# A change to a kernel

A Trainium2 kernel in raw Bass. Each change is traced through the code before it is run; then its result is given, and at the end why.

## The inputs

From the reference program:

~~~python
kernel_name = 'mk_seq_preln_d2_jaxref_r8_0a0efd'
~~~

The reference program's inputs, by name, type and shape:

~~~text
L0_attn_x: float32 [8, 256, 128]
L0_attn_qkv_w: float32 [384, 128]
L0_attn_qkv_b: float32 [384]
L0_attn_out_w: float32 [128, 128]
L0_attn_out_b: float32 [128]
L0_attn_decay_alpha: float32 [16]
L0_ffn_weight: float32 [128, 128]
L0_ffn_aux_weight1: float32 [128, 128]
L0_ffn_aux_weight2: float32 [128, 128]
L0_ffn_bias: float32 [128]
L1_attn_W_q: float32 [128, 128]
L1_attn_W_k: float32 [128, 128]
L1_attn_W_v: float32 [128, 128]
L1_attn_W_o: float32 [128, 128]
L1_attn_W_down_kv: float32 [128, 32]
L1_attn_W_up_k: float32 [32, 128]
L1_attn_W_up_v: float32 [32, 128]
L1_ffn_k0: bool [256, 512]
L1_ffn_k1: bool [512, 512]
L1_ffn_k2: bool [512, 128]
L1_ffn_s0: float32 []
L1_ffn_s1: float32 []
L1_ffn_s2: float32 []
~~~

## The kernel

This version passes the check below. Parts that the changes do not touch are left out, as marked.

~~~python
from contextlib import ExitStack
import concourse.bass as bass
from concourse import mybir
F32 = mybir.dt.float32
F16 = mybir.dt.float16
I32 = mybir.dt.int32
U32 = mybir.dt.uint32
U8 = mybir.dt.uint8
ACT = mybir.ActivationFunctionType
ALU = mybir.AluOpType
P = 128
B, T, D = 8, 256, 128
H, HD = 16, 8
ITEMS = 2 * B
HEADS = ITEMS * H
QT = T // P
HALF = H // 2
FEAT = 512
EPS = 1e-5
LAMBDA = 0.01
NEG_BIG = -3.0e38
SCALE = (HD ** -0.5, D ** -0.5)
PART_ROWS = 2 * HD
# ... lines 24 to 28 left out
SHARED = {"qk": 7, "acc": 7, "att": 7, "proj": 7, "xn": 7, "v": 6, "ft": 6, "f0": 6, "out": 6,
          "h0": 6, "h1": 6, "h2": 6, "h3": 7}
ENDING = {15: {"acc": 4, "att": 0, "proj": 1, "ft": 4, "h0": 6, "h1": 7, "h2": 4, "h3": 6, "out": 7},
          14: {"h2": 1, "h3": 2, "out": 3}}
SLOTS = {
    "qk": (2, 2), "v": (3, 3), "xn": (14, 14), "stats0": (2, 2), "stats1": (3, 3), "mean": (4, 4), "norm": (10, 10),
    "hi": (4, 4), "low": (4, 4), "pool_norm": (8, 8), "pool_ffn": (0, 0), "bias": (12, 12),
    "acc_out": (6, 6), "acc": (8, 8), "acc_out0": (8, 8), "acc_out1": (8, 8), "acc_out2": (9, 9), "att": (10, 10),
    "proj": (12, 12), "f_stats0": (13, 13), "f_stats1": (14, 14), "f_mean": (15, 15), "f_norm": (1, 1),
    "ft": (4, 4), "f0": (6, 6), "f0_add": (8, 8), "low_in": (5, 5), "h0": (7, 7), "low0": (8, 8), "h1": (11, 11),
    "low1": (12, 12), "h2_out": (1, 1), "low2": (2, 2), "h3_out": (6, 6), "low3": (7, 7), "out": (10, 10),
}
ORDER = [HALF * r + 2 * j + e for r in range(2) for e in range(2) for j in range(4)]
def layer_of(item):
    return item // B
def has(item):
    return 0 <= item < ITEMS
def has0(item):
# ... lines 47 to 54 stand in the diff
    with ExitStack() as ctx:
        program(nc, ctx, a)
def program(nc, ctx, a):
    def sb(name, shape, dt=F32):
        return ctx.enter_context(nc.sbuf_tensor(name, shape, dt))
    def sem(name):
        return ctx.enter_context(nc.semaphore(name))
    def need(eng, semaphore, value):
        if value > 0:
            eng.wait_ge(semaphore, value)
    x_sb = sb("x_sb", [P, B * QT, D])
    ident = sb("ident", [P, P])
    w0_raw = sb("w0_raw", [P, 4, D])
# ... lines 68 to 72 left out
    bias0_rows = sb("bias0_rows", [3, D])
    bias0_cols = sb("bias0_cols", [P, 3])
# ... lines 75 to 84 left out
    w0_t = sb("w0_t", [P, 4, D])
# ... lines 86 to 88 left out
    wa_t = sb("wa_t", [P, D])
    w_eff = sb("w_eff", [P, 3, D])
    bias_row = sb("bias_row", [1, D])
    bias_bc = sb("bias_bc", [P, D])
    bq_s = sb("bq_s", [P, 2])
    ones_row = sb("ones_row", [1, P])
    eps_c = sb("eps_c", [P, QT])
    mhalf = sb("mhalf", [P, QT])
# ... lines 97 to 102 stand in the diff
    toe_abs = sb("toe_abs", [P, 3 * P])
    adist = sb("adist", [P, H, 3 * P])
    decay = sb("decay", [P, 3 * P])
    w_ff0 = sb("w_ff0", [P, FEAT], F16)
    w_ff1 = sb("w_ff1", [P, 4, FEAT], F16)
    w_ff2 = sb("w_ff2", [P, 4, D], F16)
    stack = sb("stack", [P, 2, 2, H, T], F16)
    vpad = sb("vpad", [P, 2, QT, H, 32])
    scored = sb("scored", [P, RING, QT, T])
    probs = sb("probs", [P, RING, QT, T])
# ... lines 113 to 115 left out
    xf = sb("xf", [P, 2, T])
    parts = sb("parts", [P, 2, 2, T], F16)
    stats = sb("stats", [P, QT, 6])
    mv = sb("mv", [P, QT, 2])
    vpe = sb("vpe", [P, 2 * QT])
    negmean = sb("negmean", [P, QT])
    rstd = sb("rstd", [P, QT])
    xn = sb("xn", [P, QT, D])
    xn_t = sb("xn_t", [P, 4, T])
    acc_sb = sb("acc_sb", [P, 2 * T])
    rden = sb("rden", [P, 4, 8])
    att = sb("att", [P, QT, D])
    att_t = sb("att_t", [P, T])
# ... lines 129 to 134 left out
    fxn_t = sb("fxn_t", [P, T])
    fth = sb("fth", [P, T])
    fx16 = sb("fx16", [P, 2, T], F16)
    fr = sb("fr", [P, 2, 2 * T])
    fh = sb("fh", [P, 2, 2, 4, T], F16)
    outb = sb("outb", [P, 2, T])
    bank = [ctx.enter_context(nc.psum_tensor(f"bank{i}", [P, 512], F32)) for i in range(8)]
    ps_score, ps_acc = bank[0:2], bank[ACC_BANK]
    dqk = [nc.dram_tensor(f"dqk{p}", [2, 4, HD, H, T], F16, kind="Internal").ap() for p in range(2)]
    x_d = a["L0_attn_x"].rearrange("b (t p) d -> p (b t) d", p=P)
    out_d = a["out"].rearrange("b (t p) d -> p (b t) d", p=P)
    ld_x0 = sem("ld_x0")
# ... lines 147 to 152 stand in the diff
    ld_bf = sem("ld_bf")
    ld_s = sem("ld_s")
    ld_alpha = sem("ld_alpha")
    bf_zero = sem("bf_zero")
    id_ready = sem("id_ready")
    iota_ready = sem("iota_ready")
    const_ready = sem("const_ready")
    stack_clear = [sem("stack_clear0"), sem("stack_clear1")]
    vpad_zero = sem("vpad_zero")
    w0_ps = sem("w0_ps")
    w0_sb = sem("w0_sb")
    bq_ready = sem("bq_ready")
    wkv_ready = sem("wkv_ready")
    wp_ps = sem("wp_ps")
    wp_sb = sem("wp_sb")
    brow_ready = sem("brow_ready")
    dve_setup = sem("dve_setup")
# ... lines 170 to 176 stand in the diff
    s2_ready = sem("s2_ready")
    wff_ready = sem("wff_ready")
    ln_stats = sem("ln_stats")
    ln_rstd = sem("ln_rstd")
    ln_xn = sem("ln_xn")
    xnt_ps = sem("xnt_ps")
# ... lines 183 to 191 stand in the diff
    score_ps = sem("score_ps")
    max_ready = sem("max_ready")
    shifted = sem("shifted")
    turned = sem("turned")
    probs_ready = sem("probs_ready")
    pv_done = sem("pv_done")
    acc_ready = sem("acc_ready")
    acct_ps = sem("acct_ps")
# ... lines 200 to 221 left out
    def x_item(item):
        b = item % B
        return x_sb[:, b * QT:(b + 1) * QT, :]
    proj = ((w0_t[:, 0, :], w0_t[:, 1, :], w0_t[:, 2, :], w0_t[:, 3, :]),
            (w1_raw[:, 0, :], w_eff[:, 0, :], w_eff[:, 1, :], w1_raw[:, 3, :]))
    last_reader = {}
    def bank_free(pe, bank_index):
        if bank_index in last_reader:
            pe.wait_ge(*last_reader[bank_index])
    def pe_weights(pe, step):
        b = (6, 7, 6)[step]
        ps = bank[b]
        if step == 0:
            pe.wait_ge(wkv_ready, 1)
            bank_free(pe, b)
            pe.transpose(ps[:, 0:D], wkv[:, :], ident[:, :])
            pe.transpose(ps[:, D:2 * D], ffn0_raw[:, 0, :], ident[:, :])
            mm = pe.matmul(ps[0:1, 2 * D:3 * D], bias0_cols[:, 2:3], w0_t[:, 3, :], start=True, stop=True)
        elif step == 1:
            pe.wait_ge(wp_sb, 1)
            bank_free(pe, b)
            pe.matmul(ps[0:32, 0:D], down_raw[:, :], wt2[:, 0, :], start=True, stop=True)
            pe.matmul(ps[:, D:2 * D], ffn0_raw[:, 1, :], wt2[:, 1, :], start=True, stop=True)
            pe.wait_ge(brow_ready, 1)
            mm = pe.matmul(ps[:, 2 * D:3 * D], ones_row[:, :], bias_row[:, :], start=True, stop=True)
        else:
            pe.wait_ge(wp_sb, 2)
            pe.matmul(ps[:, 0:D], down_t[:, :], up_raw[:, 0, :], start=True, stop=True)
            pe.matmul(ps[:, D:2 * D], down_t[:, :], up_raw[:, 1, :], start=True, stop=True)
            mm = pe.matmul(ps[:, 2 * D:3 * D], wa_t[:, :], ffn0_raw[:, 2, :], start=True, stop=True)
        mm.then_inc(wp_ps, 1)
        last_reader[b] = (wp_sb, step + 1)
    def act_weights(act, step):
        ps = bank[(6, 7, 6)[step]]
        act.wait_ge(wp_ps, step + 1)
        if step == 0:
            cp = act.activation(wt2[:, :, :].rearrange("p n d -> p (n d)"), ps[:, 0:2 * D], ACT.Copy)
        elif step == 1:
            act.activation(down_t[:, :], ps[0:32, 0:D], ACT.Copy)
            act.activation(wa_t[:, :], ps[:, D:2 * D], ACT.Copy)
            cp = act.activation(bias_bc[:, :], ps[:, 2 * D:3 * D], ACT.Copy)
        else:
            cp = act.activation(w_eff[:, :, :].rearrange("p n d -> p (n d)"), ps[:, 0:3 * D], ACT.Copy)
# ... lines 265 to 275 stand in the diff
                           stack[0:K_SCORE, par, 1, h, :], start=True, stop=True)
        mm.then_inc(score_ps, 1)
    def pe_turn(pe, c):
        pe.wait_ge(shifted, c + 1)
        need(pe, probs_ready, c + 1 - len(TURN_BANKS))
        out, r = turn_bank(c), c % RING
        for t in range(QT):
            pe.matmul(out[:, :].rearrange("p (k t q) -> p t k q", k=QT, t=QT)[:, t, :, :],
# ... lines 284 to 286 left out
        for k in range(QT):
            for t in range(QT):
                mm = pe.matmul(out[:, k * T + t * P:k * T + (t + 1) * P], scored[:, r, t, k * P:(k + 1) * P],
                               ident[:, :], start=False, stop=True, is_transpose=True, skip_group_check=True)
        mm.then_inc(turned, 1)
    def pe_pv(pe, it, g):
        pe.wait_ge(probs_ready, H * it + 4 * g + 4)
        if g == 0:
            need(pe, acc_ready, it)
            pe.wait_ge(v_sb, it + 1)
        r, e = g // 2, g % 2
        for t in range(QT):
            for j in range(4):
                mm = pe.matmul(ps_acc[32 * j:32 * j + 32, r * T:(r + 1) * T],
                               vpad[:, it % 2, t, HALF * r + 2 * j + e, :], probs[:, (4 * g + j) % RING, t, :],
                               start=(e == 0 and t == 0), stop=(e == 1 and t == 1))
        mm.then_inc(pv_done, 1)
    def pe_transpose_pair(pe, b, src):
        for t in range(QT):
            mm = pe.transpose(bank[b][:, t * P:(t + 1) * P], src[:, t, :], ident[:, :])
        return mm
    def pe_hidden(pe, it, g, tiles):
# ... lines 309 to 316 left out
        for j in tiles:
# ... lines 318 to 320 left out
            for n, (w, v) in enumerate(terms):
                mm = pe.matmul(bank[b][:, j * T:(j + 1) * T], w, v, start=(n == 0), stop=(n == len(terms) - 1))
        if tiles[-1] == 1:
            mm.then_inc(h_ps, 1)
            last_reader[b] = (h_sb, 4 * n1 + g + 1)
    def pe_qk(pe, it):
        b = bank_of("qk", it)
        pe.wait_ge(xnt_sb, it + 1)
        bank_free(pe, b)
        for w in range(2):
# ... lines 331 to 337 stand in the diff
        return mm
    def pe_v(pe, it):
        b = bank_of("v", it)
        bank_free(pe, b)
        pe_token_product(pe, b, xn_t[:, it % 4, :], proj[layer_of(it)][2]).then_inc(v_ps, 1)
        last_reader[b] = (v_sb, it + 1)
    def pe_acc_t(pe, it):
        b = bank_of("acc", it)
        pe.wait_ge(acc_ready, it + 1)
        bank_free(pe, b)
        for blk in range(4):
            mm = pe.transpose(bank[b][:, blk * P:(blk + 1) * P], acc_sb[:, blk * P:(blk + 1) * P], ident[:, :])
        mm.then_inc(acct_ps, 1)
        last_reader[b] = (att_ready, it + 1)
    def pe_att_t(pe, it):
# ... lines 353 to 356 left out
        last_reader[b] = (attt_sb, it + 1)
    def pe_proj(pe, it):
        b = bank_of("proj", it)
        pe.wait_ge(attt_sb, it + 1)
        bank_free(pe, b)
        pe_token_product(pe, b, att_t, proj[layer_of(it)][3]).then_inc(proj_ps, 1)
        last_reader[b] = (x_attended, it + 1)
    def pe_ft(pe, it):
# ... lines 365 to 368 left out
        last_reader[b] = (ft_sb, it + 1)
    def pe_f0(pe, it):
# ... lines 371 to 373 left out
        for t in range(QT):
            out = bank[b][:, t * D:(t + 1) * D]
            pe.matmul(out, fxn_t[:, t * P:(t + 1) * P], w_eff[:, 2, :], start=True, stop=False)
            mm = pe.matmul(out, ones16[:, :], bf16[:, :], start=False, stop=True)
        mm.then_inc(f0_ps, 1)
        last_reader[b] = (f0_tanh, it + 1)
    def pe_out(pe, it):
# ... lines 381 to 383 left out
        for t in range(QT):
            for n, (k, p) in enumerate([(k, p) for k in range(4) for p in range(2)]):
                mm = pe.matmul(bank[b][:, t * D:(t + 1) * D], fh[:, 1, p, k, t * P:(t + 1) * P],
                               w_ff2[:, k, :], start=(n == 0), stop=(n == 7))
        mm.then_inc(h2_ps, 1)
        last_reader[b] = (out_ready, it - B + 1)
    def pe_xn_t(pe, it):
        b = bank_of("xn", it)
        pe.wait_ge(ln_xn, it + 1)
        bank_free(pe, b)
        pe_transpose_pair(pe, b, xn).then_inc(xnt_ps, 1)
        last_reader[b] = (xnt_sb, it + 1)
    def pe_iteration(pe, i):
        a0, f, late = i - 1, i - 2, i - 3
        for s in range(H):
            c = H * i + s
# ... lines 400 to 405 left out
            if s == 0 and has1(late):
                pe_hidden(pe, late, 2, [1])
            if s == at("qk", i) and has(i + 2):
                pe_qk(pe, i + 2)
# ... lines 410 to 413 left out
            if s in (4, 6) and has1(late):
# ... lines 415 to 419 left out
            for g in range(2):
                if s == at(f"h{g}", i) and has1(f):
                    pe_hidden(pe, f, g, [0, 1])
            if s == at("out", i) and has1(late):
                pe_out(pe, late)
            if s == at("att", i) and has(a0):
                pe_att_t(pe, a0)
            if s == at("proj", i) and has(a0):
                pe_proj(pe, a0)
            if s == at("xn", i) and has(i + 3):
# ... lines 430 to 437 stand in the diff
        pe_hidden(pe, a, 2, [1])
        pe_turn(pe, HEADS - 3)
        pe_pv(pe, c, 2)
        pe_turn(pe, HEADS - 2)
        pe_ft(pe, b)
        pe_turn(pe, HEADS - 1)
        pe_hidden(pe, a, 3, [0, 1])
        pe_pv(pe, c, 3)
# ... lines 446 to 467 left out
    def dve_ln_stats(dve, n, tiles):
        if n == 0:
            dve.wait_ge(ld_x0, 16)
        elif n == 1:
            dve.wait_ge(ld_x1, 16)
        elif n == 3:
            dve.wait_ge(ld_x, 16)
        elif layer_of(n) == 1:
            dve.wait_ge(x_ffn0, n - B + 1)
        dve_stats(dve, x_item(n), stats, ln_stats, tiles)
    def dve_ln_mean(dve, n):
        need(dve, ln_xn, n)
        dve_mean(dve, n, stats, mv, ln_stats)
    def dve_max(dve, c):
        it, s = c // H, c % H
        h, r = ORDER[s], c % RING
        if c == H * B:
            dve.wait_ge(tab1_ready, 1)
        dve.wait_ge(score_ps, c + 1)
        need(dve, turned, c + 1 - RING)
        one = layer_of(it) == 1
        tab = decay[:, :] if one else adist[:, h, :]
        for t in range(QT):
            red = dve.tensor_tensor_reduce(
                scored[:, r, t, :], ps_score[s % 2][:, t * T:(t + 1) * T],
                tab[:, (1 - t) * P:(1 - t) * P + T], 1.0, NEG_BIG, ALU.mult if one else ALU.add, ALU.max,
# ... lines 494 to 504 stand in the diff
        if step == 0:
            dve.wait_ge(acct_ps, m + 1)
            den = acc.rearrange("p (b j c) -> p b j c", b=4, c=16)
            dve.reciprocal(rden[:, :, :], den[:, :, :, HD]).then_inc(rden_ready, 1)
            return
        if step == 1:
            dve.wait_ge(rden_ready, m + 1)
            need(dve, attt_ps, m)
        t = step - 1
        num = acc.rearrange("p (r t j c) -> p t r j c", r=2, t=2, c=16)[:, t, :, :, 0:HD]
        rd = rden[:, t:4:2, :].unsqueeze(3).to_broadcast([P, 2, 8, HD])
        tt = dve.tensor_tensor(att[:, t, :].rearrange("p (r j c) -> p r j c", r=2, c=HD), num, rd, ALU.mult)
        if step == 2:
            tt.then_inc(att_ready, 1)
    def dve_residual(dve, m):
# ... lines 520 to 522 left out
        dve.tensor_tensor(x_item(m), bank[bank_of("proj", m)][:, 0:T].rearrange("p (t d) -> p t d", t=QT), x_item(m),
                          ALU.add).then_inc(x_attended, 1)
# ... lines 525 to 527 left out
    def dve_f_mean(dve, f):
        need(dve, f_xn, f)
        dve_mean(dve, f, fstats, fmv, f_stats)
    def dve_out(dve, it):
# ... lines 532 to 535 left out
        dve.scalar_tensor_tensor(out=outb[:, b % 2, :], in0=bank[bank_of("out", it)][:, 0:T], scalar=s_cols[:, 2:3],
                                 in1=x_item(b).rearrange("p t d -> p (t d)"),
                                 op0=ALU.mult, op1=ALU.add).then_inc(out_ready, 1)
    def dve_iteration(dve, i):
        n = i + 3
        for s in range(H):
            dve_max(dve, H * i + s)
            for t in range(QT):
                if s == at(f"stats{t}", i) and has(n):
                    dve_ln_stats(dve, n, [t])
            if s == at("mean", i) and has(n):
                dve_ln_mean(dve, n)
            if s == at("hi", i) and has(i + 2):
                dve_hi(dve, i + 2)
            for step in range(3):
                if s == at(f"acc_out{step}", i) and has(i - 1):
                    dve_attention(dve, i - 1, step)
            if s == at("out", i) and has1(i - 3):
                dve_out(dve, i - 3)
            if s == at("proj", i) and has(i - 1):
                dve_residual(dve, i - 1)
            for t in range(QT):
                if s == at(f"f_stats{t}", i) and has(i - 1):
# ... lines 559 to 564 stand in the diff
            if i == 0 and s == 5:
                dve.wait_ge(ld_bo, 16)
                dve.wait_ge(wp_sb, 1)
                dve.tensor_tensor(bias_row[:, :], bank[6][0:1, 2 * D:3 * D], bo_row[:, :],
                                  ALU.add).then_inc(brow_ready, 1)
    def dve_end(dve):
        a, b, c = ITEMS - 3, ITEMS - 2, ITEMS - 1
        low_hidden(dve, a, 2)
        low_input(dve, b)
        low_hidden(dve, a, 3)
        low_hidden(dve, b, 0)
        for step in range(3):
            dve_attention(dve, c, step)
# ... lines 578 to 589 left out
    def act_hidden(act, it, g):
# ... lines 591 to 594 left out
        need(act, h_lo, n - 1)
        if g in (0, 1):
            need(act, h_ps, 4 * (it - B))
        else:
            need(act, h2_ps, it - B)
        l, b = g // 2, bank_of(f"h{g}", it)
        act.activation(fh[:, l, 0, 2 * (g % 2):2 * (g % 2) + 2, :], bank[b][:, :].rearrange("p (k c) -> p k c", k=2),
                       ACT.Relu, scale=s2_cols[:, l:l + 1])
        act.activation(fr[:, g % 2, :], bank[b][:, :], ACT.Relu, scale=s2_cols[:, l:l + 1]).then_inc(h_sb, 1)
    def act_exp(act, c):
        act.wait_ge(turned, c + 1)
        if c % 4 == 0:
            need(act, pv_done, c // 4 - 1)
        act.activation(probs[:, c % RING, :, :], turn_bank(c)[:, :].rearrange("p (a c) -> p a c", a=2),
# ... lines 609 to 618 stand in the diff
        else:
            act.activation(xf[:, :, :].rearrange("p a c -> p (a c)"), ps[:, :], ACT.Copy).then_inc(qk_out, 1)
    def act_v(act, it):
        act.wait_ge(v_ps, it + 1)
        need(act, pv_done, 4 * (it - 1))
        if it == 0:
            act.wait_ge(const_ready, 2)
        dst = vpad[:, it % 2, :, :, :].rearrange("p t (g e) (f c) -> p (t g) e f c", e=2, f=2)
        src = bank[bank_of("v", it)][:, 0:T].rearrange("p (g e c) -> p g e c", e=2, c=HD)
        for e in range(2):
            cp = act.activation(dst[:, :, e, e, 0:HD], src[:, :, e, :], ACT.Copy)
        cp.then_inc(v_sb, 1)
    def act_acc(act, m):
        act.wait_ge(pv_done, 4 * (m + 1))
        need(act, acct_ps, m)
        act.activation(acc_sb[:, :], ps_acc[:, :], ACT.Copy).then_inc(acc_ready, 1)
    def act_ft(act, f):
        ps = bank[bank_of("ft", f)]
        act.wait_ge(ft_ps, f + 1)
        if layer_of(f) == 0:
            need(act, f0_ps, f)
        else:
            need(act, f_lo, f - B)
            if f == B:
                act.wait_ge(f0_ps, B)
            need(act, h_ps, 4 * (f - B) - 2)
            act.activation(fx16[:, 0, :], ps[:, 0:T], ACT.Copy)
        act.activation(fxn_t[:, :], ps[:, 0:T], ACT.Copy).then_inc(ft_sb, 1)
    def act_att(act, m):
        act.wait_ge(attt_ps, m + 1)
        need(act, proj_ps, m)
        act.activation(att_t[:, :], bank[bank_of("att", m)][:, 0:T], ACT.Copy).then_inc(attt_sb, 1)
    def act_tanh(act, f):
        act.wait_ge(f0_ps, f + 1)
        need(act, x_ffn0, f)
        act.activation(fth[:, :], bank[bank_of("f0", f)][:, 0:T], ACT.Tanh).then_inc(f0_tanh, 1)
    def act_xn(act, n):
        act.wait_ge(xnt_ps, n + 1)
        need(act, v_ps, n - 3)
        act.activation(xn_t[:, n % 4, :], bank[bank_of("xn", n)][:, 0:T], ACT.Copy).then_inc(xnt_sb, 1)
    def act_norm_ffn(act, f):
        act_norm(act, f, fnegmean, frstd, fxn, f_rstd, f_xn, ft_ps)
    def act_norm_attention(act, n):
        act_norm(act, n, negmean, rstd, xn, ln_rstd, ln_xn, xnt_ps)
    def act_norm(act, it, nm, r, out, r_sem, xn_sem, out_sem):
        act.wait_ge(r_sem, 3 * (it + 1))
        need(act, out_sem, it)
        for t in range(QT):
            cp = act.activation(out[:, t, :], x_item(it)[:, t, :], ACT.Identity, bias=nm[:, t:t + 1],
                                scale=r[:, t:t + 1])
        cp.then_inc(xn_sem, 1)
    def act_iteration(act, i):
        for s in range(H):
            c = H * i + s
            if c >= LAG:
                act_exp(act, c - LAG)
            if s == at("h2_out", i) and has1(i - 3):
# ... lines 676 to 678 left out
            if s == at("qk", i) and has(i + 2):
                act_qk(act, i + 2)
# ... lines 681 to 686 left out
            if s == at("h3_out", i) and has1(i - 3):
                act_hidden(act, i - 3, 3)
            if s == at("f0", i) and has0(i - 2):
                act_tanh(act, i - 2)
            for g in range(2):
                if s == at(f"h{g}", i) and has1(i - 2):
                    act_hidden(act, i - 2, g)
            if s == at("att", i) and has(i - 1):
                act_att(act, i - 1)
            if s == at("norm", i) and has(i + 3):
                act_norm_attention(act, i + 3)
# ... lines 698 to 707 stand in the diff
        act_hidden(act, a, 2)
        act_exp(act, HEADS - 3)
        act_norm_ffn(act, b)
        act_exp(act, HEADS - 2)
        act_ft(act, b)
        act_exp(act, HEADS - 1)
        act_hidden(act, a, 3)
        act_acc(act, c)
# ... lines 716 to 724 left out
    def pool_norm(pool, it, m, v, nm, r, st_sem, r_sem, xn_sem):
        pool.wait_ge(st_sem, 4 * (it + 1))
        need(pool, xn_sem, it)
        pool.tensor_tensor(v[:, QT:2 * QT], m[:, :, 0], minus1[:, :], ALU.mult)
        pool.tensor_tensor(v[:, 0:QT], m[:, :, 1], eps_c[:, :], ALU.add).then_inc(r_sem, 1)
        pool.wait_ge(r_sem, 3 * it + 1)
        pool.tensor_tensor(r[:, :], v[:, 0:QT], mhalf[:, :], ALU.pow).then_inc(r_sem, 1)
        pool.wait_ge(r_sem, 3 * it + 2)
        pool.tensor_tensor(nm[:, :], v[:, QT:2 * QT], r[:, :], ALU.mult).then_inc(r_sem, 1)
    def pool_norm_attention(pool, it):
        pool_norm(pool, it, mv, vpe, negmean, rstd, ln_stats, ln_rstd, ln_xn)
    def pool_norm_ffn(pool, f):
        pool_norm(pool, f, fmv, fvpe, fnegmean, frstd, f_stats, f_rstd, f_xn)
    def pool_shift(pool, c):
        r = c % RING
        pool.wait_ge(max_ready, c + 1)
        pool.tensor_scalar(negmax[:, 2 * r:2 * r + 2], mx[:, 2 * r:2 * r + 2], -1.0, None,
                           ALU.mult).then_inc(shifted, 1)
    def low_input(eng, f):
        eng.wait_ge(ft_sb, f + 1)
        eng.tensor_tensor(fx16[:, 1, :], fxn_t[:, :], fx16[:, 0, :], ALU.subtract).then_inc(f_lo, 1)
    def low_hidden(eng, it, g):
        n = 4 * (it - B) + g
        eng.wait_ge(h_sb, n + 1)
        need(eng, h_lo, n)
        l, k = g // 2, 2 * (g % 2)
        eng.tensor_tensor(fh[:, l, 1, k:k + 2, :], fr[:, g % 2, :].rearrange("p (k c) -> p k c", k=2),
                          fh[:, l, 0, k:k + 2, :], ALU.subtract).then_inc(h_lo, 1)
    def pool_bias(pool, it):
        if it == 0:
            pool.wait_ge(wp_sb, 2)
        pool.wait_ge(ln_xn, it + 1)
        pool.tensor_tensor(x_item(it), x_item(it), bias_bc[:, :].unsqueeze(1).to_broadcast([P, QT, D]),
                           ALU.add).then_inc(x_biased, 1)
    def pool_iteration(pool, i):
        f, late, n = i - 2, i - 3, i + 3
        for s in range(H):
            pool_shift(pool, H * i + s)
            if s == at("pool_ffn", i) and has(f):
                pool_norm_ffn(pool, f)
            if s == at("low2", i) and has1(late):
                low_hidden(pool, late, 2)
            if s == at("low", i) and has(i + 2):
                low_qk(pool, i + 2)
            if s == at("low_in", i) and has1(f):
# ... lines 770 to 775 stand in the diff
                pool.wait_ge(f0_tanh, f + 1)
                pool.tensor_tensor(x_item(f), x_item(f), fth[:, :].rearrange("p (t d) -> p t d", t=QT),
                                   ALU.add).then_inc(x_ffn0, 1)
            for g in range(2):
                if s == at(f"low{g}", i) and has1(f):
                    low_hidden(pool, f, g)
            if s == at("bias", i):
# ... lines 783 to 805 stand in the diff
    def sp_out(sp, it):
        b = it - B
        sp.wait_ge(out_ready, b + 1)
        sp.dma_start(out_d[:, b * QT:(b + 1) * QT, :],
                     outb[:, b % 2, :].rearrange("p (t d) -> p t d", t=QT)).then_inc(out_stored[b % 2], 16)
    def clear(eng, par, w):
        eng.memset(stack[0:K_SCORE, par, w, :, :].rearrange("p h t -> p (h t)").bitcast(U32),
                   0).then_inc(stack_clear[par], 1)
    block = ctx.enter_context(nc.Block())
# ... lines 815 to 826 stand in the diff
            sp.dma_start(w1_raw[:, n, :], a[name]).then_inc(ld_w1, 16)
        for n, name in enumerate(("L0_ffn_weight", "L0_ffn_aux_weight1", "L0_ffn_aux_weight2")):
            sp.dma_start(ffn0_raw[:, n, :], a[name]).then_inc(ld_w1, 16)
        sp.dma_start(down_raw[:, :], a["L1_attn_W_down_kv"]).then_inc(ld_w1, 16)
        sp.dma_start(up_raw[:, 0, :], a["L1_attn_W_up_k"]).then_inc(ld_w1, 16)
        sp.dma_start(up_raw[:, 1, :], a["L1_attn_W_up_v"]).then_inc(ld_w1, 16)
        sp.dma_start(bo_row[:, :], a["L0_attn_out_b"].rearrange("(o n) -> o n", o=1)).then_inc(ld_bo, 16)
        sp.wait_ge(bf_zero, 1)
        for r in (0, 32, 64):
            sp.dma_start(bf_rows[r:r + 1, :], a["L0_ffn_bias"].rearrange("(o n) -> o n", o=1)).then_inc(ld_bf, 16)
        sp_bounce(sp, 1)
        for i in range(ITEMS):
            if has(i + 1):
                sp_stack(sp, i + 1)
            if i == 0:
                for n in range(3):
                    sp.dma_start(s_cols[:, n:n + 1], a[f"L1_ffn_s{n}"].partition_broadcast(P)).then_inc(ld_s, 16)
                for lo, hi, name in ((0, 2, "L1_ffn_k0"), (2, 6, "L1_ffn_k1")):
                    sp.dma_start(bool_raw[:, lo * FEAT:hi * FEAT].rearrange("p (n f) -> p n f", f=FEAT),
                                 a[name].rearrange("(n p) f -> p n f", p=P)).then_inc(ld_bool, 16)
                sp.dma_start(bool_raw[:, 6 * FEAT:6 * FEAT + 4 * D].rearrange("p (n f) -> p n f", n=4),
                             a["L1_ffn_k2"].rearrange("(n p) f -> p n f", p=P)).then_inc(ld_bool, 16)
            if has(i + 2):
                sp_bounce(sp, i + 2)
            if has1(i - 3):
                sp_out(sp, i - 3)
        for it in range(ITEMS - 3, ITEMS):
            sp_out(sp, it)
        for p in range(2):
            sp.wait_ge(out_stored[p], 16 * B // 2)
    @block.gpsimd
    def _(pool):
        pool.memset(ident[:, :], 0.0).then_inc(id_ready, 1)
        pool.wait_ge(id_ready, 1)
        pool.affine_select(out=ident[:, :], in_=ident[:, :], compare_op=ALU.not_equal, fill=1.0, base=0,
                           pattern=[[-1, P]], channel_multiplier=1).then_inc(id_ready, 1)
        pool.wait_ge(id_ready, 2)
        pool.tensor_copy(ident16[:, :], ident[:, :]).then_inc(id_ready, 1)
        pool.iota(toe_i[:, :], [[-1, 3 * P]], base=P, channel_multiplier=1).then_inc(iota_ready, 1)
        pool.memset(eps_c[:, :], EPS)
        pool.memset(mhalf[:, :], -0.5)
        pool.memset(minus1[:, :], -1.0)
        pool.memset(ones16[:, :], 1.0)
# ... lines 870 to 876 stand in the diff
            ms = pool.memset(vpad[:, :, :, :, :].rearrange("p a t (g e) c -> p (a t g) e c", e=2)
                             [:, :, e, 16 * e + HD:16 * e + HD + 1], 1.0)
        ms.then_inc(const_ready, 1)
        pool_norm_attention(pool, 1)
# ... lines 881 to 887 stand in the diff
        pool_norm_ffn(pool, ITEMS - 1)
    @block.vector
    def _(dve):
        done = [0]
        def step(ins):
# ... lines 893 to 915 stand in the diff
        step(dve.tensor_scalar(al_tmp[:, 1, :], al_tmp[:, 0, :], -1.0, None, ALU.mult))
# ... lines 917 to 927 stand in the diff
            if i == 0:
                dve.wait_ge(ld_bf, 48)
                step(dve.tensor_copy(bf_hi[:, :], bf_rows[:, :]))
                step(dve.tensor_tensor(bf_rest[:, :], bf_rows[:, :], bf_hi[:, :], ALU.subtract))
                step(dve.tensor_copy(bf_lo[:, :], bf_rest[:, :]))
                step(dve.tensor_tensor(bf_last[:, :], bf_rest[:, :], bf_lo[:, :], ALU.subtract))
                step(dve.tensor_copy(bf16[:, :], bf_hi[:, :]))
                dve.tensor_copy(bf16[32:33, :], bf_lo[32:33, :])
                dve.tensor_copy(bf16[64:65, :], bf_last[64:65, :]).then_inc(bf_ready, 1)
            if i == 3:
                dve.wait_ge(tab1_exp, 1)
                dve.tensor_scalar(decay[:, :], decay[:, :], SCALE[1], None, ALU.mult).then_inc(tab1_ready, 1)
                dve.wait_ge(ld_s, 48)
                dve.tensor_scalar(s2_cols[:, :], s_cols[:, :], 2.0, None, ALU.mult).then_inc(s2_ready, 1)
            if i == 4:
                dve.wait_ge(ld_bool, 48)
                dve.tensor_tensor(w_ff0[:, :], bool_raw[:, 0:FEAT], bool_raw[:, FEAT:2 * FEAT],
                                  ALU.subtract).then_inc(wff_ready, 1)
            if i == 5:
                dve.wait_ge(wff_ready, 1)
                dve.tensor_scalar(w_ff0[:, :], w_ff0[:, :], 2.0, None, ALU.mult).then_inc(wff_ready, 1)
                dve.tensor_scalar(w_ff2[:, :, :].rearrange("p n f -> p (n f)"),
                                  bool_raw[:, 6 * FEAT:6 * FEAT + 4 * D], 2.0, -1.0, ALU.mult,
                                  ALU.add).then_inc(wff_ready, 1)
            if 5 <= i < 9:
                k = i - 5
                dve.tensor_scalar(w_ff1[:, k, :], bool_raw[:, (2 + k) * FEAT:(3 + k) * FEAT], 2.0, -1.0,
                                  ALU.mult, ALU.add).then_inc(wff_ready, 1)
# ... lines 956 to 995 stand in the diff
                pe.wait_ge(bf_ready, 1)
            if i == B + 1:
                pe.wait_ge(wff_ready, 7)
        pe_end(pe)
_INS = ['L0_attn_x', 'L0_attn_qkv_w', 'L0_attn_qkv_b', 'L0_attn_out_w', 'L0_attn_out_b', 'L0_attn_decay_alpha',
        'L0_ffn_weight', 'L0_ffn_aux_weight1', 'L0_ffn_aux_weight2', 'L0_ffn_bias', 'L1_attn_W_q', 'L1_attn_W_k',
        'L1_attn_W_v', 'L1_attn_W_o', 'L1_attn_W_down_kv', 'L1_attn_W_up_k', 'L1_attn_W_up_v', 'L1_ffn_k0',
        'L1_ffn_k1', 'L1_ffn_k2', 'L1_ffn_s0', 'L1_ffn_s1', 'L1_ffn_s2']
# ... lines 1004 to 1020 left out
~~~

## The check

Each version is built for the chip and then run in the instruction-level simulator with its race detector on. The run must end, and the outputs must be finite and agree with the reference within bounds. A version can fail by a data race, a semaphore race, a deadlock, NaN or inf, wrong values, a read of memory that it has not written, or a refusal by the build. The simulator fills memory that was never written with NaN and refuses most reads of bytes that still belong to an earlier tile.

## Change 1, to the kernel above

~~~diff
--- before.py
+++ after.py
@@ -47,8 +47,9 @@
     return has(item) and layer_of(item) == 0
 def has1(item):
     return has(item) and layer_of(item) == 1
+FIRST = {"qk": 9, "hi": 11, "low": 11, "stats0": 6, "stats1": 7, "mean": 8, "norm": 11}
 def at(step, i):
-    return SLOTS[step][has1(i)]
+    return FIRST.get(step, SLOTS[step][0]) if i == 0 else SLOTS[step][has1(i)]
 def bank_of(step, item):
     return ENDING.get(item, SHARED).get(step, SHARED[step])
 def build(nc, a):
@@ -97,6 +98,7 @@
     minus1 = sb("minus1", [P, QT])
     al = sb("al", [P, H])
     al_tmp = sb("al_tmp", [P, 4, H])
+    al_warm = sb("al_warm", [P, H])
     toe_i = sb("toe_i", [P, 3 * P], I32)
     toe = sb("toe", [P, 3 * P])
     toe_neg = sb("toe_neg", [P, 3 * P])
@@ -147,6 +149,7 @@
     ld_x1 = sem("ld_x1")
     ld_x = sem("ld_x")
     ld_w0 = sem("ld_w0")
+    ld_wv = sem("ld_wv")
     ld_w1 = sem("ld_w1")
     ld_bool = sem("ld_bool")
     ld_bo = sem("ld_bo")
@@ -170,7 +173,6 @@
     al_abs = sem("al_abs")
     softplus = sem("softplus")
     adist_ready = sem("adist_ready")
-    toe_ready = sem("toe_ready")
     bf_ready = sem("bf_ready")
     tab1_exp = sem("tab1_exp")
     tab1_ready = sem("tab1_ready")
@@ -183,9 +185,17 @@
     xnt_sb = sem("xnt_sb")
     qk_ps = sem("qk_ps")
     qk_out = sem("qk_out")
+    wv_ps = sem("wv_ps")
+    q0_ps = sem("q0_ps")
+    k0_ps = sem("k0_ps")
+    q0_sb = sem("q0_sb")
+    q0_hi = sem("q0_hi")
+    q0_lo = sem("q0_lo")
+    k0_sb = sem("k0_sb")
     hi_ready = sem("hi_ready")
     lo_ready = sem("lo_ready")
     bounced = sem("bounced")
+    ld_first = [sem("ld_first0"), sem("ld_first1")]
     ld_stack = [sem("ld_stack0"), sem("ld_stack1")]
     v_ps = sem("v_ps")
     v_sb = sem("v_sb")
@@ -265,11 +275,15 @@
         cp.then_inc(wp_sb, 1)
     def turn_bank(c):
         return bank[TURN_BANKS[c % len(TURN_BANKS)]]
+    def stack_loads(item):
+        return 32 * (item // 2 + item % 2)
     def pe_scores(pe, c):
         it, s = c // H, c % H
         h, par = ORDER[s], it % 2
-        if s == 0:
-            pe.wait_ge(ld_stack[par], 32 * (it // 2 + 1))
+        if it == 0 and s % HALF == 0:
+            pe.wait_ge(ld_first[s // HALF], 32)
+        if it > 0 and s == 0:
+            pe.wait_ge(ld_stack[par], stack_loads(it))
         need(pe, max_ready, c - 1)
         for t in range(QT):
             mm = pe.matmul(ps_score[s % 2][:, t * T:(t + 1) * T], stack[0:K_SCORE, par, 0, h, t * P:(t + 1) * P],
@@ -331,7 +345,7 @@
             mm = pe.matmul(bank[b][:, w * T:(w + 1) * T], proj[layer_of(it)][w], xn_t[:, it % 4, :],
                            start=True, stop=True)
         mm.then_inc(qk_ps, 1)
-        last_reader[b] = (qk_out, it + 1)
+        last_reader[b] = (qk_out, it)
     def pe_token_product(pe, b, lhs_t, weight):
         for t in range(QT):
             mm = pe.matmul(bank[b][:, t * D:(t + 1) * D], lhs_t[:, t * P:(t + 1) * P], weight, start=True, stop=True)
@@ -430,8 +444,10 @@
                 pe_xn_t(pe, i + 3)
             if s == 15 and has1(f):
                 pe_hidden(pe, f, 2, [0])
-            if i == 0 and s in (4, 6, 8):
-                pe_weights(pe, s // 2 - 2)
+            if i == 0 and s == 6:
+                pe_xn_t(pe, 2)
+            if i == 0 and s in (4, 8, 12):
+                pe_weights(pe, s // 4 - 1)
     def pe_end(pe):
         a, b, c = ITEMS - 3, ITEMS - 2, ITEMS - 1
         pe_turn(pe, HEADS - 4)
@@ -494,11 +510,11 @@
                 mx[:, 2 * r + t:2 * r + t + 1])
         red.then_inc(max_ready, 1)
     def dve_hi(dve, n):
-        dve.wait_ge(qk_out, n + 1)
-        need(dve, bounced, 128 * n)
+        dve.wait_ge(qk_out, n)
+        dve.wait_ge(bounced, 128 * n)
         dve.tensor_copy(parts[:, 0, :, :], xf[:, :, :]).then_inc(hi_ready, 1)
     def low_qk(eng, n):
-        eng.wait_ge(hi_ready, n + 1)
+        eng.wait_ge(hi_ready, n)
         eng.tensor_tensor(parts[:, 1, :, :], xf[:, :, :], parts[:, 0, :, :], ALU.subtract).then_inc(lo_ready, 1)
     def dve_attention(dve, m, step):
         acc = bank[bank_of("acc", m)][:, :]
@@ -559,6 +575,10 @@
                     dve_f_stats(dve, i - 1, [t])
             if s == at("f_mean", i) and has(i - 1):
                 dve_f_mean(dve, i - 1)
+            if i == 0 and s == 1:
+                dve_ln_stats(dve, 2, range(QT))
+            if i == 0 and s == 2:
+                dve_ln_mean(dve, 2)
             if i == 0 and s == 3:
                 dve.wait_ge(ld_w1, 160)
                 dve.tensor_tensor(wkv[:, :], w1_raw[:, 1, :], w1_raw[:, 2, :], ALU.add).then_inc(wkv_ready, 1)
@@ -609,10 +629,10 @@
                        ACT.Exp).then_inc(probs_ready, 1)
     def act_qk(act, n):
         ps = bank[bank_of("qk", n)]
-        act.wait_ge(qk_ps, n + 1)
+        act.wait_ge(qk_ps, n)
         need(act, lo_ready, n)
         if layer_of(n) == 0:
-            if n == 0:
+            if n == 1:
                 act.wait_ge(bq_ready, 1)
             act.activation(xf[:, 0, :], ps[:, 0:T], ACT.Identity, bias=bq_s[:, 0:1], scale=SCALE[0])
             act.activation(xf[:, 1, :], ps[:, T:2 * T], ACT.Identity, bias=bq_s[:, 1:2]).then_inc(qk_out, 1)
@@ -698,10 +718,13 @@
             if s == at("xn", i) and has(i + 3):
                 act_xn(act, i + 3)
             if i == 2 and s == 7:
-                act.wait_ge(toe_ready, 1)
                 act.activation(decay[:, :], toe_abs[:, :], ACT.Exp, scale=-LAMBDA).then_inc(tab1_exp, 1)
-            if i == 0 and s in (4, 6, 8):
-                act_weights(act, s // 2 - 2)
+            if i == 0 and s == 5:
+                act_norm_attention(act, 2)
+            if i == 0 and s == 6:
+                act_xn(act, 2)
+            if i == 0 and s in (4, 8, 12):
+                act_weights(act, s // 4 - 1)
     def act_end(act):
         a, b, c = ITEMS - 3, ITEMS - 2, ITEMS - 1
         act_exp(act, HEADS - 4)
@@ -770,6 +793,8 @@
                 low_input(pool, f)
             if s == at("low3", i) and has1(late):
                 low_hidden(pool, late, 3)
+            if i == 0 and s == 3:
+                pool_norm_attention(pool, 2)
             if s == at("pool_norm", i) and has(n):
                 pool_norm_attention(pool, n)
             if s == at("f0_add", i) and has0(f):
@@ -783,23 +808,33 @@
                 for m in (range(4) if i == 0 else [n]):
                     if has0(m):
                         pool_bias(pool, m)
-    def bounce(eng, n, w):
-        for a_ in range(2):
-            for b_ in range(2):
-                eng.dma_start(dqk[n % 2][w, 2 * a_ + b_].rearrange("d h t -> h d t"),
-                              parts[:, a_ if w else b_, w, :]).then_inc(bounced, 16)
+    def bounce(eng, n, w, halves):
+        for p in halves:
+            for copy in range(2):
+                row = 2 * p + copy if w else 2 * copy + p
+                eng.dma_start(dqk[n % 2][w, row].rearrange("d h t -> h d t"), parts[:, p, w, :]).then_inc(bounced, 16)
     def sp_bounce(sp, n):
         sp.wait_ge(lo_ready, n + 1)
-        need(sp, ld_stack[n % 2], 32 * (n // 2))
-        bounce(sp, n, 0)
-        if n > 0:
-            bounce(sp, n, 1)
+        if n == 2:
+            for half in range(2):
+                sp.wait_ge(ld_first[half], 32)
+        elif n > 2:
+            sp.wait_ge(ld_stack[n % 2], stack_loads(n - 2))
+        for w in range(2):
+            bounce(sp, n, w, (0, 1))
     def sp_stack(sp, n):
         par = n % 2
         sp.wait_ge(bounced, 128 * (n + 1))
         need(sp, score_ps, H * (n - 1))
         if n < 2:
             sp.wait_ge(stack_clear[par], 2)
+        if n == 0:
+            for half in range(2):
+                hs = slice(HALF * half, HALF * (half + 1))
+                for w in range(2):
+                    sp.dma_start(stack[0:2 * PART_ROWS, 0, w, hs, :],
+                                 dqk[0][w][:, :, hs, :].rearrange("r d h t -> (r d) h t")).then_inc(ld_first[half], 16)
+            return
         for w in range(2):
             sp.dma_start(stack[0:2 * PART_ROWS, par, w, :, :],
                          dqk[par][w].rearrange("r d h t -> (r d) h t")).then_inc(ld_stack[par], 16)
@@ -815,12 +850,12 @@
     @block.sync
     def _(sp):
         sp.dma_start(x_sb[:, 0:QT, :], x_d[:, 0:QT, :]).then_inc(ld_x0, 16)
-        sp.dma_start(w0_raw[:, 0:3, :], a["L0_attn_qkv_w"].rearrange("(n p) d -> p n d", p=P)).then_inc(ld_w0, 16)
-        sp.dma_start(w0_raw[:, 3, :], a["L0_attn_out_w"]).then_inc(ld_w0, 16)
-        sp.dma_start(bias0_rows[:, :], a["L0_attn_qkv_b"].rearrange("(n p) -> n p", p=P)).then_inc(ld_w0, 16)
         sp.dma_start(al[:, :], a["L0_attn_decay_alpha"].partition_broadcast(P)).then_inc(ld_alpha, 16)
         sp.dma_start(x_sb[:, QT:3 * QT, :], x_d[:, QT:3 * QT, :]).then_inc(ld_x1, 16)
-        sp_bounce(sp, 0)
+        sp.wait_ge(q0_hi, 1)
+        bounce(sp, 0, 0, (0,))
+        sp.wait_ge(q0_lo, 1)
+        bounce(sp, 0, 0, (1,))
         sp_stack(sp, 0)
         sp.dma_start(x_sb[:, 3 * QT:, :], x_d[:, 3 * QT:, :]).then_inc(ld_x, 16)
         for n, name in enumerate(("L1_attn_W_q", "L1_attn_W_k", "L1_attn_W_v", "L1_attn_W_o")):
@@ -870,7 +905,10 @@
         pool.memset(ones_row[:, :], 1.0).then_inc(const_ready, 1)
         pool.memset(bf_rows[:, :], 0.0).then_inc(bf_zero, 1)
         pool.wait_ge(const_ready, 1)
-        pool_norm_attention(pool, 0)
+        pool.wait_ge(ln_rstd, 1)
+        pool.tensor_tensor(rstd[:, :], vpe[:, 0:QT], mhalf[:, :], ALU.pow).then_inc(ln_rstd, 2)
+        clear(pool, 0, 0)
+        clear(pool, 0, 1)
         pool.memset(vpad[:, :, :, :, :], 0.0).then_inc(vpad_zero, 1)
         pool.wait_ge(vpad_zero, 1)
         for e in range(2):
@@ -881,7 +919,6 @@
         clear(pool, 1, 0)
         clear(pool, 1, 1)
         low_qk(pool, 1)
-        pool_norm_attention(pool, 2)
         for i in range(ITEMS):
             pool_iteration(pool, i)
         pool_norm_ffn(pool, ITEMS - 2)
@@ -893,23 +930,34 @@
             done[0] += 1
             ins.then_inc(dve_setup, 1)
             dve.wait_ge(dve_setup, done[0])
-        clear(dve, 0, 0)
-        clear(dve, 0, 1)
         dve_ln_stats(dve, 0, range(QT))
         dve_ln_mean(dve, 0)
+        dve.wait_ge(ln_stats, 4)
+        dve.tensor_scalar(vpe[:, 0:QT], mv[:, :, 1], EPS, None, ALU.add).then_inc(ln_rstd, 1)
         dve.wait_ge(ld_alpha, 16)
         step(dve.tensor_scalar(al_tmp[:, 0, :], al[:, :], -1.0, None, ALU.mult))
         dve.tensor_tensor(al_tmp[:, 1, :], al[:, :], al_tmp[:, 0, :], ALU.max).then_inc(al_abs, 1)
+        dve.wait_ge(ln_rstd, 3)
+        for t in range(QT):
+            norm = dve.tensor_scalar(xn[:, t, :], x_sb[:, t, :], mv[:, t, 0:1], rstd[:, t:t + 1], ALU.subtract, ALU.mult)
+        norm.then_inc(ln_xn, 1)
         dve.wait_ge(w0_sb, 1)
         dve.tensor_scalar(bq_s[:, 0:1], bias0_cols[:, 0:1], SCALE[0], None, ALU.mult)
         dve.tensor_copy(bq_s[:, 1:2], bias0_cols[:, 1:2]).then_inc(bq_ready, 1)
+        dve.wait_ge(q0_ps, 1)
+        dve.tensor_scalar(xf[:, 0, :], bank[7][:, 0:T], bias0_cols[:, 0:1], SCALE[0], ALU.add, ALU.mult).then_inc(q0_sb, 1)
+        dve.wait_ge(q0_sb, 1)
+        dve.tensor_copy(parts[:, 0, 0, :], xf[:, 0, :]).then_inc(q0_hi, 1)
+        dve.wait_ge(q0_hi, 1)
+        dve.tensor_tensor(parts[:, 1, 0, :], xf[:, 0, :], parts[:, 0, 0, :], ALU.subtract).then_inc(q0_lo, 1)
+        dve.wait_ge(k0_sb, 2)
+        dve.tensor_tensor(parts[:, 1, 1, :], xf[:, 1, :], parts[:, 0, 1, :], ALU.subtract).then_inc(lo_ready, 1)
         dve.wait_ge(iota_ready, 1)
         step(dve.tensor_copy(toe[:, :], toe_i[:, :]))
         step(dve.tensor_scalar(toe_neg[:, :], toe[:, :], -1.0, None, ALU.mult))
-        dve.tensor_tensor(toe_abs[:, :], toe[:, :], toe_neg[:, :], ALU.max).then_inc(toe_ready, 1)
-        dve_hi(dve, 0)
-        low_qk(dve, 0)
-        dve.wait_ge(toe_ready, 1)
+        step(dve.tensor_tensor(toe_abs[:, :], toe[:, :], toe_neg[:, :], ALU.max))
+        dve_ln_stats(dve, 1, range(QT))
+        dve_ln_mean(dve, 1)
         dve.wait_ge(softplus, 2)
         step(dve.scalar_tensor_tensor(out=al_tmp[:, 0, :], in0=al[:, :], scalar=0.0, in1=al_tmp[:, 3, :],
                                       op0=ALU.max, op1=ALU.add))
@@ -917,11 +965,7 @@
         for h in ORDER:
             ts = dve.tensor_scalar(adist[:, h, :], toe_abs[:, :], al_tmp[:, 1, h:h + 1], None, ALU.mult)
         ts.then_inc(adist_ready, 1)
-        dve_ln_stats(dve, 1, range(QT))
-        dve_ln_mean(dve, 1)
         dve_hi(dve, 1)
-        dve_ln_stats(dve, 2, range(QT))
-        dve_ln_mean(dve, 2)
         dve.wait_ge(adist_ready, 1)
         for i in range(ITEMS):
             dve_iteration(dve, i)
@@ -956,40 +1000,57 @@
         dve_end(dve)
     @block.scalar
     def _(act):
+        act.dma_start(w0_raw[:, 0:2, :], a["L0_attn_qkv_w"][0:2 * P, :].rearrange("(n p) d -> p n d", p=P)).then_inc(ld_w0, 16)
+        act.dma_start(bias0_rows[:, :], a["L0_attn_qkv_b"].rearrange("(n p) -> n p", p=P)).then_inc(ld_w0, 16)
+        act.dma_start(w0_raw[:, 2, :], a["L0_attn_qkv_w"][2 * P:3 * P, :]).then_inc(ld_wv, 16)
+        act.dma_start(w0_raw[:, 3, :], a["L0_attn_out_w"]).then_inc(ld_wv, 16)
         act.wait_ge(w0_ps, 1)
         act.activation(bias0_cols[:, :], bank[7][:, 0:3], ACT.Copy)
-        act.activation(w0_t[:, :, :].rearrange("p n d -> p (n d)"), bank[6][:, :], ACT.Copy).then_inc(w0_sb, 1)
-        act_norm_attention(act, 0)
+        act.activation(w0_t[:, 0:2, :].rearrange("p n d -> p (n d)"), bank[6][:, 0:2 * D], ACT.Copy).then_inc(w0_sb, 1)
         act_xn(act, 0)
-        act_qk(act, 0)
+        act.wait_ge(wv_ps, 1)
+        act.activation(w0_t[:, 2:4, :].rearrange("p n d -> p (n d)"), bank[4][:, 0:2 * D], ACT.Copy).then_inc(w0_sb, 1)
+        act.wait_ge(k0_ps, 1)
+        act.activation(xf[:, 1, :], bank[6][:, 0:T], ACT.Identity, bias=bias0_cols[:, 1:2]).then_inc(k0_sb, 1)
+        act.activation(parts[:, 0, 1, :], bank[6][:, 0:T], ACT.Identity, bias=bias0_cols[:, 1:2]).then_inc(k0_sb, 1)
+        act.wait_ge(k0_sb, 2)
+        bounce(act, 0, 1, (0,))
         act.wait_ge(lo_ready, 1)
-        bounce(act, 0, 1)
+        bounce(act, 0, 1, (1,))
         act.wait_ge(al_abs, 1)
         act.activation(al_tmp[:, 2, :], al_tmp[:, 1, :], ACT.Exp, scale=-1.0).then_inc(softplus, 1)
         act.wait_ge(softplus, 1)
         act.activation(al_tmp[:, 3, :], al_tmp[:, 2, :], ACT.Ln, bias=1.0).then_inc(softplus, 1)
+        act.activation(al_warm[:, :], al_tmp[:, 2, :], ACT.Exp)
         act_norm_attention(act, 1)
         act_xn(act, 1)
         act_qk(act, 1)
-        act_norm_attention(act, 2)
-        act_xn(act, 2)
         for i in range(ITEMS):
             act_iteration(act, i)
         act_end(act)
     @block.tensor
     def _(pe):
-        pe.wait_ge(ld_w0, 48)
         pe.wait_ge(id_ready, 2)
-        for n in range(4):
+        for n in range(8):
+            pe.transpose(bank[0][:, 0:P], ident[:, :], ident[:, :])
+        pe.wait_ge(ld_w0, 32)
+        for n in range(2):
             pe.transpose(bank[6][:, n * D:(n + 1) * D], w0_raw[:, n, :], ident[:, :])
         pe.transpose(bank[7][:, 0:3], bias0_rows[:, :], ident[0:3, 0:3]).then_inc(w0_ps, 1)
         last_reader[6] = last_reader[7] = (w0_sb, 1)
-        pe.wait_ge(id_ready, 3)
         pe_xn_t(pe, 0)
-        pe_qk(pe, 0)
+        pe.wait_ge(ld_wv, 32)
+        for n in range(2):
+            mm = pe.transpose(bank[4][:, n * D:(n + 1) * D], w0_raw[:, 2 + n, :], ident[:, :])
+        mm.then_inc(wv_ps, 1)
+        pe.wait_ge(xnt_sb, 1)
+        pe.matmul(bank[7][:, 0:T], proj[0][0], xn_t[:, 0, :], start=True, stop=True).then_inc(q0_ps, 1)
+        pe.matmul(bank[6][:, 0:T], proj[0][1], xn_t[:, 0, :], start=True, stop=True).then_inc(k0_ps, 1)
+        last_reader[6], last_reader[7] = (k0_sb, 2), (q0_sb, 1)
         pe_xn_t(pe, 1)
         pe_qk(pe, 1)
-        pe_xn_t(pe, 2)
+        pe.wait_ge(w0_sb, 2)
+        pe.wait_ge(id_ready, 3)
         for i in range(ITEMS):
             pe_iteration(pe, i)
             if i == 1:
~~~

### Trace

1. The diff, in order.
- `FIRST`/`at`: for i = 0 only, qk 9, hi 11, low 11, stats 6 and 7, mean 8, norm 11.
- `al_warm`: 64 bytes per partition. New semaphores: `ld_wv`, `wv_ps`, `q0_*`, `k0_*`, `ld_first`. `toe_ready` is dropped.
- `pe_scores` and `stack_loads`: item 0 waits on `ld_first` per half.
- `qk_ps`, `qk_out` and `hi_ready` counts drop by one, since item 0 bypasses `pe_qk`, `act_qk` and `dve_hi`.
- PE/DVE/ACT/Pool loops: item 2's stats, norm and transpose move into i = 0; the weights steps move to s = 4, 8, 12.
- `bounce`, `sp_bounce`, `sp_stack`: rows per half and a split first load.
- SP, Pool, DVE, ACT, PE preambles: w0 loads on ACT, item 0 norm on DVE and Pool, Q on DVE from bank 7, K on ACT from bank 6, V and out weights through bank 4, eight warm transposes into bank 0.

2. Item 0 norm. DVE waits `ln_stats` 4, writes `vpe[:, 0:QT]` and raises `ln_rstd` to 1. Pool waits 1, takes the power, and adds 2, giving 3. DVE waits 3, then normalises with `mv` and `rstd`, raising `ln_xn` to 1. Item 1 in `pool_norm` waits `ln_stats` 8 and `ln_xn` 1, then counts 4, 5, 6, so `rstd` and `vpe` are free. Subtract-then-multiply equals the old scale plus bias. `negmean` is unwritten for item 0, but nobody reads it then.

3. Is `.then_inc(ln_rstd, 2)` legal on a compute instruction? The Trainium skill's kernel guide, under Key Constraints, says DMA semaphores step by 16 and compute semaphores by 1. It reports no builder check for it, and the call takes an amount. As a count it is exact: only DVE can meet the wait of 1, and the wait of 3 needs Pool's step. This remains a residual build risk.

4. Preamble banks. `pe_xn_t(pe, 0)` uses bank 7 and `bank_free` waits `w0_sb` 1, which ACT raises after copying banks 7 and 6; the Trainium skill's PSUM page makes ScalarE a strict FIFO. Q overwrites bank 7 after `xnt_sb` 1; K overwrites bank 6 under the earlier `w0_sb` wait. `pe_xn_t(pe, 1)` waits `q0_sb` 1, so DVE has left bank 7. Bank 4 is copied by ACT, raising `w0_sb` to 2, which PE awaits before the loop. That covers any first user of bank 4, even with `TURN_BANKS` left out. The warm transposes share bank 0 only with later PE writes, and no reader exists until `score_ps`.

5. ACT reads `bias0_cols` for K without a wait on its own write. Is it ordered? `act_xn` waits `xnt_ps` 1, and PE raised that only after `w0_sb` 1. Closed.

6. Item 0 Q and K data. DVE computes (psum + bias) * SCALE, the same as psum * SCALE + bq_s. `q0_sb` and `q0_hi` separate the dependent DVE operations. `k0_sb` 2 covers both `xf[:, 1, :]` and `parts[:, 0, 1, :]` before the low part, which raises `lo_ready` to 1. DMAs: SP waits `q0_hi` for part 0 and `q0_lo` for part 1; ACT waits `k0_sb` 2 and then `lo_ready` 1. Each of four calls issues two DMAs, 8 * 16 = 128, which `sp_stack` awaits.

7. Row order. Old w = 0: row 2a+b takes part b. New: `2 * copy + p` gives rows 0, 2 from part 0 and 1, 3 from part 1. Old w = 1: part a; new `2 * p + copy` gives rows 0, 1 from part 0. Identical.

8. Shifted counts. `pe_qk(1)` is the first, so `qk_ps` = 1 and `act_qk(1)` waits 1, with `lo_ready` 1 freeing `xf`. `qk_out` = 1; `dve_hi(1)` waits 1 and `bounced` 128. `hi_ready` = 1; `low_qk(1)` waits 1 and `lo_ready` becomes 2, which `sp_bounce(1)` expects. Item 2: `qk_out` 2, `bounced` 256, `hi_ready` 2, `lo_ready` 3. Item 15: `qk_ps` 15. `last_reader` `(qk_out, it)` agrees.

9. Stack loads. Item 0 goes in two halves: two DMAs of 16 per `ld_first`. `ORDER` s = 0..7 is heads 0..7 and s = 8..15 is heads 8..15, matching `hs`. Item 1 gives `stack_loads` 32; item 2, 32; item 3, 64; item 15, 32 * (7 + 1) = 256, eight odd loads. Item 14, 224, seven even loads. `sp_bounce(2)` waits both halves before overwriting `dqk[0]`; `sp_bounce(3)` waits 32 on parity 1; n = 4 waits `stack_loads(2)` = 32. `stack[0]` is cleared by Pool, two increments, before `stack_clear[0]` 2 releases the load.

10. Startup deadlock? SP issues `ld_alpha` and `ld_x1` before waiting `q0_hi`. DVE reaches `q0_ps` after `ln_xn` 1, `w0_sb` 1; PE needs `ln_xn` 1, `ld_wv` 32, and `xnt_sb` 1 from ACT. ACT waits `wv_ps`, which PE raises before waiting `xnt_sb`. `lo_ready` 1 needs `k0_sb` 2 behind DVE's own earlier waits. ACT then waits `al_abs`, already raised. DVE raises `ln_stats` to 8 before waiting `softplus` 2, so Pool's norm 1 proceeds. `dve_hi(1)` needs `qk_out` 1, which depends on nothing later in DVE. No cycle.

11. i = 0. DVE s = 1, 2 does item 2's stats; its x columns lie in `QT:3 * QT`, covered by `ld_x1`. `ln_stats` reaches 12, Pool s = 3 raises `ln_rstd` to 9, ACT s = 5 raises `ln_xn` to 3, PE s = 6 transposes, ACT s = 6 copies. DVE s = 8 mean for item 3 needs `ln_xn` 3. Pool s = 8 gives `ln_rstd` 12, ACT s = 11 gives `ln_xn` 4, and `pool_bias` at s = 12 waits for it. The PE turn call inside `pe_iteration` is left out, but `pe_end` and `act_end` both start at HEADS - 4, so the lags match and ACT at s = 5 needs a turn PE already issued.

12. Weights steps. Step 0 at s = 4 needs `wkv_ready` from DVE s = 3, after `ld_w1` 160 (4+3+1+2 loads = 160). Step 1 at s = 8 takes bank 7 after `xnt_sb` 3, and its last matmul waits `brow_ready` from DVE s = 5. `pe_qk(2)` at s = 9 waits `wp_sb` 2. Step 2 at s = 12 takes bank 6 with no `bank_free`: is there another user between? Items for ft, f0, out and hidden are negative at i = 0, and v is slot 3. DVE's read of bank 6 precedes `brow_ready`, which PE awaited. Closed.

13. Removed `toe_ready`. ACT reads `toe_abs` at i = 2. DVE waits its own `dve_setup` after the write, then raises `max_ready` later; `shifted` and `turned` carry that to ACT. DVE's own reads follow `step`. `al_warm` reads `al_tmp[:, 2, :]` after `softplus` 1 and nobody reads the result.

14. Forecast: no fault is found in ordering, counts or values. The riskiest new access is the early bank 4 transpose, closed by `pe.wait_ge(w0_sb, 2)`, with the K split closed by `k0_sb` 2. What remains is the increment of 2 and the left-out lines. A pass is expected.

Verdict before the run: it passes the check (chance of passing: 86 in 100).

### Result

The version passed the check. It also gave the right result on a Trainium2 chip.

## Why change 1 passed

A near version failed with a data race:

~~~text
RaceCondition: Single-core race (core 0)
READ(mhalf) without proper synchronization with prior op WRITE(mhalf) which is Pool instruction #11, but this READ is only synchronized with Pool instructions through #7.
Prior Instruction I-328 :  PL Memset out=[dt.float32@mhalf_set:[[2, 128], [1, 2]]] mode=Const constant=3204448256 
Current Instruction I-334 :  PL TensorTensor out=[dt.float32@rstd_set:[[2, 128], [1, 2]]] in=[dt.float32@vpe_set:[[4, 128], [1, 2]], dt.float32@mhalf_set:[[2, 128], [1, 2]]] op=AluOpType.pow  update:S[ln_rstd]+=2
~~~

From that version to this one:

~~~diff
--- before.py
+++ after.py
@@ -905,4 +905,5 @@
         pool.memset(ones_row[:, :], 1.0).then_inc(const_ready, 1)
         pool.memset(bf_rows[:, :], 0.0).then_inc(bf_zero, 1)
+        pool.wait_ge(const_ready, 1)
         pool.wait_ge(ln_rstd, 1)
         pool.tensor_tensor(rstd[:, :], vpe[:, 0:QT], mhalf[:, :], ALU.pow).then_inc(ln_rstd, 2)
~~~

The tightest place is the split norm of item 0 on Pool. The new power reads `mhalf[:, :]`, which Pool itself wrote with `pool.memset(mhalf[:, :], -0.5)`. The rule comes from the message: a Pool read of bytes an earlier Pool instruction wrote needs synchronization that covers the writer.

`pool.wait_ge(const_ready, 1)` supplies it. The increment sits on `pool.memset(ones_row[:, :], 1.0)`, issued after the `mhalf` memset, so meeting it covers that memset too. The near version lacks only this wait. There `pool.wait_ge(ln_rstd, 1)` is met by DVE's `tensor_scalar` into `vpe`, which orders `vpe` but says nothing of Pool's constants. The message names exactly that pair: Memset I-328 writing `mhalf`, TensorTensor I-334 reading it with `update:S[ln_rstd]+=2`, synchronized with Pool only through #7 while the writer is #11.

Before the change the same wait stood ahead of `pool_norm_attention(pool, 0)`, whose power read `mhalf`; the diff keeps it as a context line.

`mhalf` is written and read over the same partitions, so each Q7 core reads its own share. The Trainium skill's GPSIMD page describes stale reads only across cores; harm on a chip from the missing wait was not run.

The trace in hindsight. The forecast was right. No printed step decided the near version's point: step 2 followed `vpe`, `rstd` and the counts 1, 3, 4 to 6, but never asked who orders `mhalf` before the new power, nor named `wait_ge(const_ready, 1)`. Step 14 put the risk in the "early bank 4 transpose" instead.
Step 13 holds: the `al_warm` Exp is issued after the Ln, and `act.wait_ge(softplus, 1)` ahead of both covers its input `al_tmp[:, 2, :]`. The recounted values in steps 8 and 9 (15; 32, 32, 64, 256, 224) and 160 in step 12 hold.
The result settles step 3's doubt: the build took the increment of 2, and the chip gave the right result. Steps 4 and 11 lean partly on left-out lines.

To carry over. When a Pool helper is split and its operation is written out inline, check every operand, constants included, for a wait covering Pool's own earlier write; a wait on another engine's semaphore does not cover it unless that engine's signal itself follows a wait that covers the write.
